# A change to a kernel

A Trainium2 kernel in raw Bass. Each change is traced through the code before it is run; then its result is given, and at the end why.

## The inputs

From the reference program:

~~~python
kernel_name = 'mk_adj_preln_d4_adj_128_13c5c0'
~~~

The reference program's inputs, by name, type and shape:

~~~text
x: float32 [32, 512, 128]
adj: float32 [512, 512]
L0_gnn_others_weight: float32 [128, 128]
L0_gnn_self_weight: float32 [128, 128]
L0_gnn_att_weight: float32 [256, 1]
L1_gnn_Wp: float32 [128, 128]
L1_gnn_bp: float32 [128]
L1_gnn_a_src: float32 [128]
L1_gnn_a_dst: float32 [128]
L1_gnn_gat_g: float32 [128]
L1_gnn_gat_b: float32 [128]
L1_gnn_eps: float32 [1]
L1_gnn_W1: float32 [128, 128]
L1_gnn_b1: float32 [128]
L1_gnn_mlp_g: float32 [128]
L1_gnn_mlp_b: float32 [128]
L1_gnn_W2: float32 [128, 128]
L1_gnn_b2: float32 [128]
L2_gnn_W: float32 [128, 128]
L2_gnn_a: float32 [256, 1]
L2_gnn_bias: float32 [128]
L3_gnn_W: float32 [2, 128, 128]
L3_gnn_e: float32 [1, 256]
L3_gnn_bias: float32 [128]
~~~

## The kernel

This version passes the check below. Parts that the changes do not touch are left out, as marked.

~~~python
from contextlib import ExitStack
import concourse.bass as bass
from concourse import mybir
P = 128
ALU = mybir.AluOpType
ACT = mybir.ActivationFunctionType
F32 = mybir.dt.float32
F32R = mybir.dt.float32r
I32 = mybir.dt.int32
AX_X = mybir.AxisListType.X
NS = 6
# ... lines 12 to 17 stand in the diff
STEPS = [
    ("load", 0, "sp"),
# ... lines 20 to 71 left out
    ("feat3", 4, "pe act dve"),
    ("agg3", 2, "pe dve"),
# ... lines 74 to 80 stand in the diff
    ("eat", 0, "dve"),
    ("ecover", 4, "pe dve"),
    ("evalue", 4, "pe dve"),
    ("emask", 0, "dve"),
    ("esoft", 0, "act dve"),
# ... lines 86 to 120 stand in the diff
    return ap.to_broadcast([ap.shape[0], P])
def repeat(ap, n):
    return ap.unsqueeze(1).to_broadcast([ap.shape[0], n, ap.shape[1]])
def gnn_kernel(nc, x, adj, Wo_d, Ws_d, att0_d, Wp_d, bp_d, asrc_d, adst_d, gatg_d, gatb_d, eps_d, W1_d, b1_d,
               mlpg_d, mlpb_d, W2_d, b2_d, Wq_d, att2_d, bias2_d, W3_d, e_d, bias3_d, out):
    B, N, F = x.shape
    T = N // P
    TG = T * G
    HALF = T // 2
    WD = F + 2
    GROUPS = B // G
    NE = e_d.shape[1]
    MB = NE // P
    assert F == P and G == 2 and T == 4 and B % G == 0 and TG * F == 1024
    ctx = ExitStack()
    with ctx:
        def sb(name, shape, dt=F32, stack=ctx):
            return stack.enter_context(nc.sbuf_tensor(name, shape, dt))
        def sem(name):
            return ctx.enter_context(nc.semaphore(name))
        ps = [ctx.enter_context(nc.psum_tensor(f"ps{i}", [P, 1024], F32)) for i in range(4)]
        ident = sb("ident", [P, P])
        ones = sb("ones", [P, P])
        minus_half = sb("minus_half", [P, TG])
        adj_top = sb("adj_top", [P, HALF, N], F32R)
        maskT = sb("maskT", [P, T, N], F32R)
# ... lines 147 to 154 left out
        Wo, Ws, W1, W2 = (sb(n, [P, F]) for n in ("Wo", "Ws", "W1", "W2"))
        W3 = sb("W3", [P, 2, F])
        wcols0 = sb("wcols0", [P, 4])
        feat1w = sb("feat1w", [P, WD])
        feat2w = sb("feat2w", [P, WD])
        pick = sb("pick", [P, P], F32R)
        bias_p = sb("bias_p", [P, WD], F32R)
        bias_1 = sb("bias_1", [P, F], F32R)
        bias_2 = sb("bias_2", [P, F], F32R)
        gat_g, gat_b, bias2, bias3 = (sb(n, [P, F]) for n in ("gat_g", "gat_b", "bias2", "bias3"))
        mlp_g, mlp_b = sb("mlp_g", [P, 1]), sb("mlp_b", [P, 1])
        X = [sb(f"X{s}", [P, TG, F]) for s in range(NS // 2)]
        low8 = sb("low8", [P, TG])
# ... lines 168 to 187 stand in the diff
        opened, home = [0] * BANKS, iter(HOMES)
        for g, name in order["pe"]:
# ... lines 190 to 218 left out
        full = [sem(f"psum_full{i}") for i in range(BANKS)]
        taken = [sem(f"psum_taken{i}") for i in range(BANKS)]
        p_full = [sem(f"matrix_full{i}") for i in range(RING)]
        sig = {n: [sem(f"{n}_{s}") for s in range(NS)] for n in (
            "result", "stored", "var", "rstd", "normed", "extent", "scaled", "hi", "lo", "range", "dexp", "by_act",
# ... lines 224 to 229 stand in the diff
            ones_r = sb("ones_r", [P, P], F32R, sc)
            WoT, WpT, WqT = (sb(n, [P, F], F32, sc) for n in ("WoT", "WpT", "WqT"))
            bprep = sb("bprep", [P, P], F32, sc)
            att0, asd, att2 = (sb(n, [P, 2], F32, sc) for n in ("att0", "asd", "att2"))
# ... lines 234 to 242 stand in the diff
            diagg = sb("diagg", [P, T, P], F32, sc)
# ... lines 244 to 269 stand in the diff
        PT = [sb(f"PT{r}", [P, T, N]) for r in range(RING)]
        with ExitStack() as sc:
            with ExitStack() as sc2:
                v3 = sb("v3", [P, T, N], F32, sc2)
                work = sb("work", [P, T, N], F32, sc2)
            upper = sb("upper", [P, T, N], F32R, sc)
            strict = sb("strict", [P, T, N], F32R, sc)
            adjn = sb("adjn", [P, T, N], F32R, sc)
            rank = sb("rank", [P, T, N], F32R, sc)
# ... lines 279 to 283 left out
            rowtot_b = sb("rowtot_b", [P, N], F32, sc)
            off_b = sb("off_b", [P, N], F32, sc)
            cntrep = sb("cntrep", [P, T, P], F32R, sc)
            below = sb("below", [P, T, NE], F32, sc)
            e255 = sb("e255", [P, 1], F32, sc)
            e_col = sb("e_col", [P, MB], F32, sc)
            e_hi = sb("e_hi", [P, MB], F32R, sc)
            e_lo = sb("e_lo", [P, MB], F32R, sc)
            m_int = sb("m_int", [P, NE], I32, sc)
            mc_int = sb("mc_int", [P, MB], I32, sc)
            m_row = sb("m_row", [P, NE], F32, sc)
            m_col = sb("m_col", [P, MB], F32, sc)
            cnt_row = sb("cnt_row", [P, T], F32, sc)
            off_col = sb("off_col", [P, T], F32, sc)
# ... lines 298 to 300 left out
            rmax = sb("rmax", [P, T], F32, sc)
            rsum = sb("rsum", [P, T], F32, sc)
# ... lines 303 to 308 stand in the diff
        LO = [low[:, :, 0:F] for low in LOW]
        LOB = [low[:, :, 0:F] for low in LOWB]
        S_SUM, S_DIF, S_Q, S_DD, S_VAR, S_MEAN, S_RSTD, S_INV, S_RS, S_A, S_B, S_Z, S_SHIFT = range(13)
# ... lines 312 to 315 left out
        nd_at = {n: k for k, n in enumerate(NORMED)}
        ATT = {"1": 0, "2": 1}
        HIS = {"a0": 0, "b0": 1, "1": 2, "3a": 3, "3b": 4, "3c": 5, "3d": 6}
# ... lines 319 to 362 stand in the diff
                nc.gpsimd.memset(ones[:], 1.0).then_inc(made["pool"], 1)
# ... lines 364 to 372 stand in the diff
                                        pattern=[[-P, T], [1, N]], channel_multiplier=-1).then_inc(made["pool"], 1)
                nc.gpsimd.affine_select(out=strict[:], in_=work1[:], compare_op=ALU.is_gt, fill=0.0, base=0,
# ... lines 375 to 404 stand in the diff
                pe.wait_ge(made["bprep"], 1)
                pe.wait_ge(made["WT"], 1)
                MM(ps[2][:, 384:386], WoT[:], att0[:], start=True, stop=True)
# ... lines 408 to 428 stand in the diff
                order = [0]
                def link(ins):
# ... lines 431 to 480 stand in the diff
                dve.wait_ge(made["gin_hi"], 1)
                for k in range(T):
                    a = V.tensor_copy(gin_hi[:, k, k * P:(k + 1) * P], diagg[:, k, :])
                link(a)
# ... lines 485 to 508 stand in the diff
            def _(sp):
                def load(u, s):
                    if u.group < NS // 2:
                        return
                    if u.group < NS:
                        sp.wait_ge(edge["done"], 1)
                    sp.wait_ge(sig["stored"][s], u.g * (16 * G) + 16)
                    for b in range(G):
                        sp.dma_start(X[s][:, b::G, :], rows_of(x, u, b)).then_inc(x_loaded[s], 16)
                def store(u, s):
                    sp.wait_ge(sig["result"][s], count(u.g, 1, 0))
# ... lines 520 to 525 left out
            def _(pe):
                T_ = nc.tensor.transpose
                def MM(o, w, m, start, stop):
                    return nc.tensor.matmul(o, w, m, start=start, stop=stop, skip_group_check=True)
                def open_tile(u, name, s, n=0):
                    slot, k = u.tile(name, n)
                    pe.wait_ge(taken[slot], k + 1)
                    return area[slot], full[slot]
                def turned(u, name, s, n):
                    slot, k = u.tile(name, n)
                    pe.wait_ge(taken[slot], k + 2)
# ... lines 537 to 665 left out
                def mlp(u, name, s, w, bias, before):
                    for b in range(G):
                        turned(u, before, s, b)
                    for h in range(2):
                        o, done = open_tile(u, name, s, h)
                        MM(o, pick[:], repeat(bias[:], 2 * G), True, False)
                        for tt in range(2):
                            for b in range(G):
# ... lines 674 to 685 stand in the diff
                    for m in range(MB):
                        for i in range(T):
                            mm = MM(o[:, m:m + 1], row_ofT[:, i, m * P:(m + 1) * P].bitcast(F32), off_col[:, i:i + 1],
# ... lines 689 to 696 stand in the diff
                            for i in range(T):
                                mm = MM(o, row_ofT[:, i, m * P:(m + 1) * P], src[:, i, :], i == 0, i == T - 1)
# ... lines 699 to 710 left out
                        o, done = open_tile(u, "eturn", s, j)
# ... lines 712 to 714 left out
                def agg3(u, s):
# ... lines 716 to 718 left out
                    for t in range(T):
# ... lines 720 to 723 left out
                        for n, (k, w, m) in enumerate(parts):
                            mm = MM(o[:, c:c + G * F], w[:, k, t * P:(t + 1) * P], m[s][:, k * G:(k + 1) * G, :],
                                    n == 0, n == len(parts) - 1)
# ... lines 727 to 733 stand in the diff
                    "norm0": lambda u, s: turn_rows(u, "norm0", s),
# ... lines 735 to 758 left out
            def _(act):
                A = nc.scalar.activation
                def filled(u, name, s, n=0):
                    slot, k = u.tile(name, n)
                    act.wait_ge(full[slot], k + 1)
                    return area[slot], taken[slot]
                def turn_rows(u, name, s):
                    for b in range(G):
# ... lines 767 to 771 left out
                        else:
                            a = A(HT[s][:, b, :], o, ACT.Relu)
# ... lines 774 to 783 stand in the diff
                    A(CS[s][:, 0, :], CF[s][:, 0:TG], ACT.Exp).then_inc(sig["by_act"][s], 1)
                def split0(u, s):
                    act.wait_ge(sig["scaled"][s], count(u.g, 2, 0))
                    A(HI[s][:], YF[s], ACT.Copy).then_inc(sig["hi"][s], 1)
                    act.wait_ge(sig["scaled"][s], count(u.g, 2, 1))
                    if u.group > 0:
                        slot, k = u.tile_of("self0", u.group - 1, 1)
                        act.wait_ge(full[slot], k + 1)
                    A(HIB[:], VA[s], ACT.Copy).then_inc(sig["hi"][s], 1)
# ... lines 793 to 822 left out
                def gin1(u, s):
                    for b in range(G):
                        o, read = filled(u, "gin1", s, b)
                        A(HT[s][:, b, :], o, ACT.Copy).then_inc(read, 1)
                def mlpa1(u, s):
                    for h in range(2):
                        o, read = filled(u, "mlpa1", s, h)
                        A(Y[s][:, 4 * h:4 * h + 4, 0:F], o.rearrange("p (r f) -> p r f", f=F), ACT.Copy).then_inc(read, 1)
                def elu2(u, s):
                    act.wait_ge(sig["gated"][s], count(u.g, 3, 2))
                    A(VA[s], YF[s], ACT.Exp).then_inc(sig["by_act"][s], 1)
                def feat3(u, s):
                    for t in range(T):
                        slot, k = u.tile("feat3", t)
# ... lines 837 to 846 stand in the diff
                        o, read = filled(u, "eedge", s, m)
                        A(at[:, m, :], o, ACT.Copy).then_inc(read, 1)
                def esoft(u, s):
# ... lines 850 to 853 left out
                def eturn(u, s):
                    for j in range(T):
                        slot, k = u.tile("eturn", j)
# ... lines 857 to 863 stand in the diff
                    "scale2": lambda u, s: normalise(u, "norm2", s, Y[s], X[s]),
                    "scale3": lambda u, s: normalise(u, "norm3", s, Y[s], X[s]),
# ... lines 866 to 886 left out
            def _(pool):
                TT, TS = nc.gpsimd.tensor_tensor, nc.gpsimd.tensor_scalar
                order = [0]
                def link(ins):
                    order[0] += 1
# ... lines 892 to 915 stand in the diff
                    def two(ap):
# ... lines 917 to 920 left out
                    TT(SM[s][:, S_B, :], SM[s][:, S_B, :], empty8[:], ALU.add).then_inc(sig["by_pool"][s], 1)
                def low0(u, s):
                    pool.wait_ge(sig["hi"][s], count(u.g, len(HIS), HIS["b0"]))
                    TT(LOB[s], VA[s], HIB[:].bitcast(F32), ALU.subtract).then_inc(sig["by_pool"][s], 1)
# ... lines 925 to 948 left out
                def link(ins):
                    order[0] += 1
                    ins.then_inc(dve_order, 1)
                    dve.wait_ge(dve_order, order[0])
                def filled(u, name, s, n=0):
                    slot, k = u.tile(name, n)
                    dve.wait_ge(full[slot], k + 1)
                    return area[slot], taken[slot]
# ... lines 957 to 1024 left out
                    dve.sem_inc(sig["scaled"][s], 1)
# ... lines 1026 to 1212 left out
                    dve.sem_inc(edge["done"], 1)
# ... lines 1214 to 1260 left out
def kernel(**inputs):
# ... lines 1262 to 1267 left out
    for name in _INS:
        a = _np.ascontiguousarray(inputs[name])
        arrays[f"in_{name}_dram"] = a
        args.append(nc.dram_tensor(f"in_{name}_dram", a.shape, _mybir.dt.from_np(a.dtype), kind="ExternalInput").ap())
    for i, (shape, dtype) in enumerate(_OUTS):
        dt = _mybir.dt.from_np(_np.dtype(dtype))
        args.append(nc.dram_tensor(f"out_{i}_dram", shape, dt, kind="ExternalOutput").ap())
# ... lines 1275 to 1278 left out
~~~

## The check

Each version is built for the chip and then run in the instruction-level simulator with its race detector on. The run must end, and the outputs must be finite and agree with the reference within bounds. A version can fail by a data race, a semaphore race, a deadlock, NaN or inf, wrong values, a read of memory that it has not written, or a refusal by the build. The simulator fills memory that was never written with NaN and refuses most reads of bytes that still belong to an earlier tile. The race detector takes semaphore waits and drains, with what follows from them, as order. Queue order serves between TensorE's matmuls and transposes, except in the row-tile case below; on another engine it does not order a compute instruction's write after an earlier compute instruction's read, whatever the distance. It also counts as data races, when nothing orders them, two engines on one PSUM bank and 32-partition quadrant, reads included; two matmuls from different row tiles of one tiling mode into one bank and quadrant; and two Pool instructions in which different Q7 cores both read or both write the same 16 partitions, the cores being counted from each operand's start partition. A wait on an engine's compute instruction covers its earlier compute instructions. Most reads of SBUF or PSUM bytes last written under another tensor's name are refused, padding included.

## Change 1, to the kernel above

~~~diff
--- before.py
+++ after.py
@@ -12,6 +12,7 @@
 G = 2
 BANKS = 8
 RING = 2
+EARLY = 2
 LN_EPS = 1e-5
 NEG = -9000000000000000.0
 TINY = 1e-30
@@ -74,7 +75,6 @@
     ("store", 0, "sp"),
 ]
 PREP = [
-    ("erank", 4, "pe act"),
     ("erow", 0, "dve"),
     ("eoffm", 1, "pe"),
     ("eedge", 4, "pe act"),
@@ -86,35 +86,34 @@
     ("eturn", 4, "pe act dve"),
 ]
 TURNS = {
-    "pe": ("ggggg0110102010g212001231424300130411003344100115152255330125202312323230203413134505010000110104114"
-           "1541424525455405025231012122234262422637667643746226377334323346434346768487866446886757578773837785"
-           "8583488488545955959959656a9a9a56a6a7979969669969766a575665a7777878777ab66b8a8ba67aa7bb8aa8bb978b89b8"
-           "ba8cba8bc89dccbdad9cb8a89dd9989caa9aaca9a9e9aacecdcdeccbecedbdcdeeb9dbddde9e9bebbbceecefbfefbffabbcd"
-           "fcfadafffdffdfcfccceccdeddccfdfdeeddffdeebefefffeebfeecdfcffbdcedfefef"),
-    "act": ("gg01102g102g0133244001120031140055110035141021230231203302211303502101001324141055441202550442530214"
-           "1521542332264247632376446227533243467336444838668763678455773635788574684847588957955598a696a66a5897"
-           "9766995a679967655976977778ab86a6b78867ab7a88ba7aa9abb8889bcabca9d8da9bca88bd989cba9a99baaaedecccecab"
-           "9ddbe9ccbdbd9cdeed9bcbeedbcbbcfefafdecfabcdeadfefdfdfccffdccecdeffdecfdfedffbeedfefbeefffbdccdecfdee"
-           "ffef"),
-    "dve": ("g021gggg1010g0g2004311210001112425300431103304101421502352021313355242023132320043113544552005001010"
-           "1140402114455125154330225014612425372224262627666334746662737372334834346673848776364588846477578887"
-           "4637855838894784565799a5998965a999a5566a5a59979966a866795a76695aa77b667787777b6a88ab6aabbb79abbb8aa7"
-           "8cbbd988a8bc8b8c8dd99ccba8add9c89bcaea9c9caa99adabcecdddecc99eeebddceeeddbba9dcea9ecbbfeecdbffbfdffb"
-           "bbefcffadeceffaffddcfcccefcfcdbdcfdceedffdddedeffeebfeefeffefcbfdcefedf"),
-    "pool": ("01201031420153240132453012015430510021421562734626237463748873386584475989a5969a6576a597ab6786787bba"
-           "bc89dac898dbace9dcaed9ebc9ebdafbcffaefdcdfcedfbefdbcefcdeffe"),
-    "sp": ("354100617228394a5b6c7d8e9fedcbaf"),
+    "pe": ("gggg0110102010g2120012314243001304110033441001151522553301252023123232302034131345050100001101041141"
+           "5414245254554050252310121222342624226376676437462263773343233464343467684878664468867575787738377858"
+           "583488488545955959959656a9a9a56a6a7979969669969766a575665a7777878777ab66b8a8ba67aa7bb8aa8bb978b89b8b"
+           "a8cba8bc89dccbdad9cb8a89dd9989caa9aaca9a9e9aacecdcdeccbecedbdcdeeb9dbddde9e9bebbbceecefbfefbffabbcdf"
+           "cfadafffdffdfcfccceccdeddccfdfdeeddffdeebefefffeebfeecdfcffbdcedfefef"),
+    "act": ("g102g102g0133244001120031140055110035141021230231203302211303502101001324141055441202550442530214152"
+           "1542332264247632376446227533243467336444838668763678455773635788574684847588957955598a696a66a5897976"
+           "6995a679967655976977778ab86a6b78867ab7a88ba7aa9abb8889bcabca9d8da9bca88bd989cba9a99baaaedecccecab9dd"
+           "be9ccbdbd9cdeed9bcbeedbcbbcfefafdecfabcdeadfefdfdfccffdccecdeffdecfdfedffbeedfefbeefffbdccdecfdeeffe"
+           "f"),
+    "dve": ("g2gggg1010g0g200431121000111242530043110330410142150235202131335524202313232004311354455200500101011"
+           "4040211445512515433022501461242537222426262766633474666273737233483434667384877636458884647757888746"
+           "37855838894784565799a5998965a999a5566a5a59979966a866795a76695aa77b667787777b6a88ab6aabbb79abbb8aa78c"
+           "bbd988a8bc8b8c8dd99ccba8add9c89bcaea9c9caa99adabcecdddecc99eeebddceeeddbba9dcea9ecbbfeecdbffbfdffbbb"
+           "efcffadeceffaffddcfcccefcfcdbdcfdceedffdddedeffeebfeefeffefcbfdcefedf"),
+    "pool": ("201031420153240132453012015430510021421562734626237463748873386584475989a5969a6576a597ab6786787bbabc"
+           "89dac898dbace9dcaed9ebc9ebdafbcffaefdcdfcedfbefdbcefcdeffe"),
+    "sp": ("3540617228394a5b6c7d8e9fedcbaf"),
 }
-HOMES = ("0123456701235647012356470351264703570357012364570123016423016420517351357642601357416012760140217634"
-         "5021756341745613745610261026103745246107361520473604752316047523041675252673041452145214567302121245"
-         "6730125647564301261275304610247530253610253610254734735476102361705243617052417053624627015301530462"
-         "7373715307416256253625037641212156043712456037601260132674501450326732514673067256174253025302536174"
-         "0253617402653165317640235417024170612470613750243750243765176502431424312431765207645207643152076431"
-         "5201576432015671453142607620531453415341762053535203542170617061706106173542062061743506742351674510"
-         "6235106325102563741072456371071030324576176032451763170245631457026270627031456702670236145614561456"
-         "1702345602137604521372137260450645137204561372041563072415630724156307241560371512541603725413760250"
-         "6254137205416451645164564372015620415370642424206153571420635714201642305710571642305716420356420356"
-         "4")
+HOMES = ("4567012356470123564703512647035703570123645701230164230164205173513576426013574160127601402176345021"
+         "7563417456137456102610261037452461073615204736047523160475230416752526730414521452145673021212456730"
+         "1256475643012612753046102475302536102536102547347354761023617052436170524170536246270153015304627373"
+         "7153074162562536250376412121560437124560376012601326745014503267325146730672561742530253025361740253"
+         "6174026531653176402354170241706124706137502437502437651765024314243124317652076452076431520764315201"
+         "5764320156714531426076205314534153417620535352035421706170617061061735420620617435067423516745106235"
+         "1063251025637410724563710710303245761760324517631702456314570262706270314567026702361456145614561702"
+         "3456021376045213721372604506451372045613720415630724156307241563072415603715125416037254137602506254"
+         "1372054164516451645643720156204153706424242061535714206357142016423057105716423057164203564203564")
 def bcast(ap, n):
     return ap.unsqueeze(2).to_broadcast([ap.shape[0], ap.shape[1], n])
 def wide(ap):
@@ -168,20 +167,21 @@
         empty8 = sb("empty8", [P, TG])
         full8 = sb("full8", [P, TG])
         share8 = sb("share8", [P, TG])
-        loaded = sem("loaded")
-        loaded_too = sem("loaded_too")
+        loaded = {n: sem("loaded_" + n) for n in ("weights", "vectors", "rest")}
         adj_loaded = sem("adj_loaded")
-        POOL_SETUP = 13
+        POOL_SETUP = 14
+        POOL_IDENT = 10
         made = {n: sem("made_" + n) for n in (
             "pool", "adjn", "maskT", "turn", "WT_ps", "WT", "rowtot", "bprep", "wvec", "gin_hi", "counts",
-            "off")}
+            "off", "off_b", "off_col", "rowtot_b", "rank")}
         edge = {n: sem("edge_" + n) for n in ("rows", "at", "masked", "exp", "soft", "hi", "done")}
         dve_order = sem("dve_order")
         act_order = sem("act_order")
         pool_order = sem("pool_order")
         order = {}
         for e, turns in TURNS.items():
-            todo = [(name for name, _, engines in steps if e in engines.split()) for steps in [STEPS] * GROUPS + [PREP]]
+            todo = [(name for name, _, engines in steps if e in engines.split())
+                    for steps in [STEPS[3:]] * EARLY + [STEPS] * (GROUPS - EARLY) + [PREP]]
             order[e] = [(int(g, GROUPS + 1), next(todo[int(g, GROUPS + 1)])) for g in turns]
         tiles_of = {name: tiles for name, tiles, _ in STEPS + PREP}
         tile_at, mat_at, mat_of = {}, {}, []
@@ -224,6 +224,30 @@
             "by_pool", "gated")}
         weigh_order = sem("weigh_order")
         x_loaded = [sem(f"x_loaded_{s}") for s in range(NS)]
+        Y, LOW, HE, LOWB, HT, HI, ST, US, CD, CF, CE, CS, MX, SM, DS, HS, SR = ([] for _ in range(17))
+        def slot_first(s):
+            with ExitStack() as sc:
+                Y.append(sb(f"Y{s}", [P, TG, WD], F32, sc))
+            LOW.append(sb(f"LOW{s}", [P, TG, WD], F32R))
+            ST.append(sb(f"ST{s}", [P, TG, 6]))
+            SM.append(sb(f"SM{s}", [P, 13, TG]))
+        def slot(s):
+            with ExitStack() as sc:
+                HE.append(sb(f"HE{s}", [P, TG, WD], F32, sc))
+            LOWB.append(sb(f"LOWB{s}", [P, TG, WD], F32R))
+            HT.append(sb(f"HT{s}", [P, G, N]))
+            HI.append(sb(f"HI{s}", [P, TG, F], F32R))
+            US.append(sb(f"US{s}", [P, TG, 4]))
+            CD.append(sb(f"CD{s}", [P, 12]))
+            CF.append(sb(f"CF{s}", [P, 2 * TG]))
+            CE.append(sb(f"CE{s}", [P, 2 * TG]))
+            CS.append(sb(f"CS{s}", [P, 2, TG], F32R))
+            MX.append(sb(f"MX{s}", [P, 8]))
+            DS.append(sb(f"DS{s}", [P, TG, 2]))
+            HS.append(sb(f"HS{s}", [P, G, 2]))
+            SR.append(sb(f"SR{s}", [P, G, F]))
+        for s in range(NS // 2):
+            slot_first(s)
         with ExitStack() as sc:
             adj_raw = sb("adj_raw", [P, T, N], F32, sc)
             work1 = sb("work1", [P, T, N], F32, sc)
@@ -234,9 +258,8 @@
             bpcol, epscol = (sb(n, [P, 1], F32, sc) for n in ("bpcol", "epscol"))
             brow = sb("brow", [P, 3, F], F32, sc)
             bhi = sb("bhi", [P, 3, F], F32R, sc)
-            blo = sb("blo", [P, 3, F], F32R, sc)
             cnt_all = sb("cnt_all", [P, T], F32, sc)
-            cnt_low = sb("cnt_low", [P, T], F32, sc)
+            cnt_half = sb("cnt_half", [P, T, 2], F32, sc)
             empty4 = sb("empty4", [P, T], F32, sc)
             asum = sb("asum", [P, 1], F32, sc)
             epsd = sb("epsd", [P, P], F32, sc)
@@ -244,26 +267,6 @@
             small = sb("small", [P, 8], F32, sc)
             wv = sb("wv", [P, 8], F32, sc)
             chi = sb("chi", [P, 1], F32R, sc)
-        Y, LOW, HE, LOWB, HT, HI, ST, US, CD, CF, CE, CS, MX, SM, DS, HS, SR = ([] for _ in range(17))
-        def slot(s):
-            with ExitStack() as sc:
-                Y.append(sb(f"Y{s}", [P, TG, WD], F32, sc))
-                HE.append(sb(f"HE{s}", [P, TG, WD], F32, sc))
-            LOW.append(sb(f"LOW{s}", [P, TG, WD], F32R))
-            LOWB.append(sb(f"LOWB{s}", [P, TG, WD], F32R))
-            HT.append(sb(f"HT{s}", [P, G, N]))
-            HI.append(sb(f"HI{s}", [P, TG, F], F32R))
-            ST.append(sb(f"ST{s}", [P, TG, 6]))
-            US.append(sb(f"US{s}", [P, TG, 4]))
-            CD.append(sb(f"CD{s}", [P, 12]))
-            CF.append(sb(f"CF{s}", [P, 2 * TG]))
-            CE.append(sb(f"CE{s}", [P, 2 * TG]))
-            CS.append(sb(f"CS{s}", [P, 2, TG], F32R))
-            MX.append(sb(f"MX{s}", [P, 8]))
-            SM.append(sb(f"SM{s}", [P, 13, TG]))
-            DS.append(sb(f"DS{s}", [P, TG, 2]))
-            HS.append(sb(f"HS{s}", [P, G, 2]))
-            SR.append(sb(f"SR{s}", [P, G, F]))
         for s in range(NS // 2):
             slot(s)
         HIB = sb("HIB", [P, TG, F], F32R)
@@ -303,6 +306,7 @@
             rinv = sb("rinv", [P, T], F32, sc)
         for s in range(NS // 2, NS):
             X.append(sb(f"X{s}", [P, TG, F]))
+            slot_first(s)
             slot(s)
         VA = [he[:, :, 0:F] for he in HE]
         YF = [y[:, :, 0:F] for y in Y]
@@ -319,44 +323,60 @@
         LOS = {"0": 0, "1": 1, "3": 2}
         def rows_of(ap, u, b):
             return ap.rearrange("b (t p) f -> b p t f", p=P)[u.all_groups(G, b)]
-        LOADS = [(Wo[:], Wo_d), (Ws[:], Ws_d), (feat1w[:, 0:F], Wp_d), (W1[:], W1_d), (W2[:], W2_d), (feat2w[:, 0:F], Wq_d),
-                 (W3[:], W3_d.rearrange("k f g -> f k g")),
-                 (att0[:, 0:1], att0_d[0:P, :]), (att0[:, 1:2], att0_d[P:2 * P, :]),
-                 (att2[:, 0:1], att2_d[0:P, :]), (att2[:, 1:2], att2_d[P:2 * P, :]),
-                 (asd[:, 0:1], asrc_d.rearrange("(p o) -> p o", o=1)),
-                 (asd[:, 1:2], adst_d.rearrange("(p o) -> p o", o=1)),
-                 (bpcol[:], bp_d.rearrange("(p o) -> p o", o=1)),
-                 (mlp_g[:], mlpg_d.rearrange("(p o) -> p o", o=1)),
-                 (mlp_b[:], mlpb_d.rearrange("(p o) -> p o", o=1)),
-                 (brow[:, 0, :], bp_d.partition_broadcast(P)),
-                 (brow[:, 1, :], b1_d.partition_broadcast(P)),
-                 (brow[:, 2, :], b2_d.partition_broadcast(P)),
-                 (gat_g[:], gatg_d.partition_broadcast(P)), (gat_b[:], gatb_d.partition_broadcast(P)),
-                 (bias2[:], bias2_d.partition_broadcast(P)), (bias3[:], bias3_d.partition_broadcast(P)),
-                 (epscol[:], eps_d.partition_broadcast(P)),
-                 (e255[:], e_d[0, NE - 1:NE].partition_broadcast(P)),
-                 *[(e_col[:, m:m + 1], e_d[0, m * P:(m + 1) * P].rearrange("(p o) -> p o", o=1))
-                   for m in range(MB)]]
+        def column(v):
+            return v.rearrange("(p o) -> p o", o=1)
+        WEIGHTS = [(Wo[:], Wo_d), (feat1w[:, 0:F], Wp_d), (feat2w[:, 0:F], Wq_d),
+                   (att0[:, 0:1], att0_d[0:P, :]), (att0[:, 1:2], att0_d[P:2 * P, :]),
+                   (asd[:, 0:1], column(asrc_d)), (asd[:, 1:2], column(adst_d)),
+                   (att2[:, 0:1], att2_d[0:P, :]), (att2[:, 1:2], att2_d[P:2 * P, :]), (bpcol[:], column(bp_d))]
+        VECTORS = [(brow[p0:p0 + 1, k, :], v.partition_broadcast(1)) for p0 in (0, 32)
+                   for k, v in enumerate((bp_d, b1_d, b2_d))] + [
+                   (epscol[:], eps_d.partition_broadcast(P)),
+                   *[(e_col[:, m:m + 1], column(e_d[0, m * P:(m + 1) * P])) for m in range(MB)]]
+        REST = [(Ws[:], Ws_d), (W1[:], W1_d), (W2[:], W2_d), (W3[:], W3_d.rearrange("k f g -> f k g")),
+                (mlp_g[:], column(mlpg_d)), (mlp_b[:], column(mlpb_d)), (e255[:], e_d[0, NE - 1:NE].partition_broadcast(P)),
+                (bias3[:], bias3_d.partition_broadcast(P)), (bias2[:], bias2_d.partition_broadcast(P)),
+                (gat_g[:], gatg_d.partition_broadcast(P)), (gat_b[:], gatb_d.partition_broadcast(P))]
+        def rstd_of(pool, link, s, inv):
+            TT, TS = nc.gpsimd.tensor_tensor, nc.gpsimd.tensor_scalar
+            sm, st = SM[s], ST[s]
+            TT(sm[:, S_DIF, :], st[:, :, 1], st[:, :, 4], ALU.subtract)
+            TT(sm[:, S_Q, :], st[:, :, 2], st[:, :, 5], ALU.add)
+            link(TT(sm[:, S_SUM, :], st[:, :, 1], st[:, :, 4], ALU.add))
+            TT(sm[:, S_DD, :], sm[:, S_DIF, :], sm[:, S_DIF, :], ALU.mult)
+            TS(sm[:, S_Q, :], sm[:, S_Q, :], 4.0 / F, 0.0 if inv else 4.0 * LN_EPS, ALU.mult, ALU.add)
+            link(TS(sm[:, S_MEAN, :], sm[:, S_SUM, :], -0.5, None, ALU.mult))
+            link(TT(sm[:, S_VAR, :], sm[:, S_Q, :], sm[:, S_DD, :], ALU.add))
+            if inv:
+                link(TT(sm[:, S_VAR, :], sm[:, S_VAR, :], sm[:, S_INV, :], ALU.mult))
+                link(TT(sm[:, S_VAR, :], sm[:, S_VAR, :], sm[:, S_INV, :], ALU.mult))
+                link(TS(sm[:, S_VAR, :], sm[:, S_VAR, :], 4.0 * LN_EPS, None, ALU.add))
+            link(TT(sm[:, S_RSTD, :], sm[:, S_VAR, :], minus_half[:], ALU.pow))
+            if inv:
+                link(TT(sm[:, S_RSTD, :], sm[:, S_RSTD, :], sm[:, S_INV, :], ALU.mult))
+            link(TS(sm[:, S_RSTD, :], sm[:, S_RSTD, :], 2.0, None, ALU.mult))
+            return TT(sm[:, S_SHIFT, :], sm[:, S_RSTD, :], sm[:, S_MEAN, :], ALU.mult)
+        def scaled(dst, src, s, func):
+            for n in range(TG):
+                a = nc.scalar.activation(dst[:, n, 0:F], src[:, n, 0:F], func, scale=SM[s][:, S_RSTD, n:n + 1],
+                                         bias=SM[s][:, S_SHIFT, n:n + 1])
+            return a
         with nc.Block() as block:
             @block.sync
             def _(sp):
                 for t in range(T):
                     sp.dma_start(adj_raw[:, t, :], adj[t * P:(t + 1) * P, :]).then_inc(adj_loaded, 16)
-                for s in range(1):
+                for s in range(NS // 2):
                     for b in range(G):
                         sp.dma_start(X[s][:, b::G, :],
                                      x.rearrange("b (t p) f -> b p t f", p=P)[s * G + b]).then_inc(x_loaded[s], 16)
-                for dst, src in LOADS[0::2]:
-                    sp.dma_start(dst, src).then_inc(loaded, 16)
-                for s in range(1, NS // 2):
-                    for b in range(G):
-                        sp.dma_start(X[s][:, b::G, :],
-                                     x.rearrange("b (t p) f -> b p t f", p=P)[s * G + b]).then_inc(x_loaded[s], 16)
+                for dst, src in REST:
+                    sp.dma_start(dst, src).then_inc(loaded["rest"], 16)
                 for s in taken:
                     sp.sem_inc(s, 1)
                 for s in sig["stored"]:
                     sp.sem_inc(s, 16)
-                sp.wait_ge(loaded, 16 * len(LOADS[0::2]))
+                sp.wait_ge(loaded["rest"], 16 * len(REST))
             @block.gpsimd
             def _(pool):
                 nc.gpsimd.memset(ident[:], 0.0).then_inc(made["pool"], 1)
@@ -364,9 +384,9 @@
                 nc.gpsimd.memset(work1[:], 1.0).then_inc(made["pool"], 1)
                 nc.gpsimd.memset(minus_half[:], -0.5).then_inc(made["pool"], 1)
                 nc.gpsimd.memset(ones_r[:].bitcast(F32), 1.0).then_inc(made["pool"], 1)
-                for bias in (bias_p, bias_1, bias_2):
-                    nc.gpsimd.memset(bias[:].bitcast(F32), 0.0).then_inc(made["pool"], 1)
-                pool.wait_ge(made["pool"], 8)
+                for zeros in (pick, bias_p, bias_1, bias_2):
+                    nc.gpsimd.memset(zeros[:].bitcast(F32), 0.0).then_inc(made["pool"], 1)
+                pool.wait_ge(made["pool"], 9)
                 nc.gpsimd.affine_select(out=ident[:], in_=ident[:], compare_op=ALU.not_equal, fill=1.0, base=0,
                                         pattern=[[-1, P]], channel_multiplier=1).then_inc(made["pool"], 1)
                 nc.gpsimd.affine_select(out=upper[:], in_=work1[:], compare_op=ALU.is_ge, fill=0.0, base=0,
@@ -375,30 +395,38 @@
                                         pattern=[[-P, T], [1, N]], channel_multiplier=-1).then_inc(made["pool"], 1)
                 nc.gpsimd.iota(m_int[:], [[1, NE]], base=0, channel_multiplier=0).then_inc(made["pool"], 1)
                 nc.gpsimd.iota(mc_int[:], [[P, MB]], base=0, channel_multiplier=1).then_inc(made["pool"], 1)
+                order = [0]
+                def link(ins):
+                    order[0] += 1
+                    ins.then_inc(pool_order, 1)
+                    pool.wait_ge(pool_order, order[0])
+                for s in range(EARLY):
+                    pool.wait_ge(sig["var"][s], 1)
+                    rstd_of(pool, link, s, False).then_inc(sig["rstd"][s], 1)
+                pool.wait_ge(loaded["rest"], 16 * len(REST))
+                nc.gpsimd.tensor_scalar(bias3[:], bias3[:], -1.0, None, ALU.add)
+                pool.sem_clear(pool_order)
             @block.tensor
             def _(pe):
                 T_, MM = nc.tensor.transpose, nc.tensor.matmul
                 pe.wait_ge(made["adjn"], 1)
-                pe.wait_ge(made["pool"], POOL_SETUP)
+                pe.wait_ge(made["pool"], POOL_IDENT)
                 for j in range(T):
                     for i in range(T):
                         o = (j % 2) * N + i * P
                         mm = T_(ps[j // 2][:, o:o + P], adjn[:, i, j * P:(j + 1) * P].bitcast(F32), ident[:])
-                mm.then_inc(made["turn"], 1)
+                    if j % 2 == 1:
+                        mm.then_inc(made["turn"], 1)
+                pe.wait_ge(loaded["weights"], 16 * len(WEIGHTS))
+                for n, w in enumerate((Wo, feat1w, feat2w)):
+                    mm = T_(ps[2][:, N + n * P:N + (n + 1) * P], w[:, 0:F], ident[:])
+                mm.then_inc(made["WT_ps"], 1)
+                pe.wait_ge(made["pool"], POOL_SETUP)
                 pe.wait_ge(made["counts"], 1)
-                for i in range(T):
-                    for k in range(T):
-                        MM(ps[2][:, 16 + i:17 + i], strict[:, k, i * P:(i + 1) * P].bitcast(F32), cnt_row[:, k:k + 1],
-                           start=(k == 0), stop=(k == T - 1))
                 for k in range(T):
                     mm = MM(ps[3][:, N:2 * N], cntrep[:, k, :], strict[:, k, :], start=(k == 0), stop=(k == T - 1))
                 mm.then_inc(made["off"], 1)
-                pe.wait_ge(loaded, 16 * len(LOADS[0::2]))
-                pe.wait_ge(loaded_too, 16 * len(LOADS[1::2]))
-                for n, w in enumerate((Wo, feat1w, feat2w)):
-                    mm = T_(ps[2][:, N + n * P:N + (n + 1) * P], w[:, 0:F], ident[:])
-                mm.then_inc(made["WT_ps"], 1)
-                pe.wait_ge(made["maskT"], 1)
+                pe.wait_ge(made["maskT"], 2)
                 for j in range(T):
                     mm = MM(ps[3][:, 0:N], ones_r[:], maskT[:, j, :], start=(j == 0), stop=(j == T - 1))
                 mm.then_inc(made["rowtot"], 1)
@@ -408,21 +436,49 @@
                 MM(ps[2][:, 386:388], WpT[:], asd[:], start=True, stop=True)
                 MM(ps[2][:, 388:390], WqT[:], att2[:], start=True, stop=True)
                 MM(ps[2][:, 390:391], bprep[:], asum[:], start=True, stop=True).then_inc(made["wvec"], 1)
+                for i in range(T):
+                    for j in range(T):
+                        mm = MM(ps[i // 2][:, (i % 2) * N:(i % 2 + 1) * N], maskT[:, j, i * P:(i + 1) * P],
+                                upper[:, j, :], start=(j == 0), stop=(j == T - 1))
+                    if i % 2 == 1:
+                        mm.then_inc(made["rank"], 1)
+                pe.wait_ge(made["off_b"], 1)
+                for i in range(T):
+                    mm = MM(ps[2][:, N + 400 + i:N + 401 + i], off_b[:, i * P:(i + 1) * P], ident[:, 0:1], start=True, stop=True)
+                mm.then_inc(made["off_col"], 1)
             @block.scalar
             def _(act):
                 A = nc.scalar.activation
-                for dst, src in LOADS[1::2]:
-                    act.dma_start(dst, src).then_inc(loaded_too, 16)
-                act.wait_ge(made["turn"], 1)
-                A(maskT[:, 0:2, :], ps[0][:].rearrange("p (a n) -> p a n", a=2), ACT.Copy)
-                A(maskT[:, 2:4, :], ps[1][:].rearrange("p (a n) -> p a n", a=2), ACT.Copy).then_inc(made["maskT"], 1)
+                for dst, src in WEIGHTS:
+                    act.dma_start(dst, src).then_inc(loaded["weights"], 16)
+                for dst, src in VECTORS:
+                    act.dma_start(dst, src).then_inc(loaded["vectors"], 16)
+                for h in range(2):
+                    act.wait_ge(made["turn"], h + 1)
+                    for k in (2 * h, 2 * h + 1):
+                        for c in range(2):
+                            n = c * (N // 2)
+                            o = (k % 2) * N + n
+                            a = A(maskT[:, k, n:n + N // 2], ps[h][:, o:o + N // 2], ACT.Copy,
+                                  accum_out=cnt_half[:, k, c:c + 1])
+                    a.then_inc(made["maskT"], 1)
                 act.wait_ge(made["WT_ps"], 1)
                 for n, w in enumerate((WoT, WpT, WqT)):
                     a = A(w[:], ps[2][:, N + n * P:N + (n + 1) * P], ACT.Copy)
                 a.then_inc(made["WT"], 1)
-                act.wait_ge(made["maskT"], 1)
+                act.wait_ge(made["off"], 1)
+                A(off_b[:], ps[3][:, N:2 * N], ACT.Copy).then_inc(made["off_b"], 1)
+                act.wait_ge(made["maskT"], 2)
                 A(gin_hi[:], maskT[:].bitcast(F32), ACT.Copy).then_inc(made["gin_hi"], 1)
-                act.wait_ge(loaded_too, 16 * len(LOADS[1::2]))
+                for s in range(EARLY):
+                    if s == 1:
+                        act.wait_ge(made["rowtot"], 1)
+                        A(rowtot_b[:], ps[3][:, 0:N], ACT.Copy)
+                        for h in range(2):
+                            act.wait_ge(made["rank"], h + 1)
+                            A(rank[:, 2 * h:2 * h + 2, :], ps[h][:].rearrange("p (a n) -> p a n", a=2), ACT.Copy)
+                    act.wait_ge(sig["rstd"][s], 1)
+                    scaled(Y[s], X[s], s, ACT.Relu).then_inc(sig["normed"][s], 1)
             @block.vector
             def _(dve):
                 V = nc.vector
@@ -431,50 +487,65 @@
                     order[0] += 1
                     ins.then_inc(dve_order, 1)
                     dve.wait_ge(dve_order, order[0])
+                def first_stats(s):
+                    dve.wait_ge(x_loaded[s], 16 * G)
+                    for n in range(TG):
+                        a = V.bn_stats(ST[s][:, n, :], X[s][:, n, :])
+                    a.then_inc(sig["var"][s], 1)
                 dve.wait_ge(adj_loaded, 16 * T)
                 V.tensor_scalar(adjn[:], adj_raw[:], 0.0, None, ALU.is_gt).then_inc(made["adjn"], 1)
-                dve.wait_ge(made["pool"], POOL_SETUP)
                 dve.wait_ge(made["adjn"], 1)
-                V.tensor_copy(m_row[:], m_int[:])
-                V.tensor_copy(m_col[:], mc_int[:])
                 link(V.reduce_sum(cnt_row[:], adjn[:].bitcast(F32), AX_X))
                 V.tensor_scalar(norow[:], cnt_row[:], 0.0, None, ALU.is_equal)
+                dve.wait_ge(made["pool"], POOL_SETUP)
                 for k in range(T):
                     a = V.tensor_scalar(cntrep[:, k, :], ones[:], cnt_row[:, k:k + 1], None, ALU.mult)
                 a.then_inc(made["counts"], 1)
+                first_stats(0)
+                dve.wait_ge(loaded["weights"], 16 * len(WEIGHTS))
+                V.tensor_tensor(asum[:], asd[:, 0:1], asd[:, 1:2], ALU.add)
+                V.tensor_scalar(bprep[:], ones[:], bpcol[:, 0:1], None, ALU.mult).then_inc(made["bprep"], 1)
                 V.tensor_copy(adj_top[:], adjn[:, 0:HALF, :].bitcast(F32))
-                dve.wait_ge(made["maskT"], 1)
+                V.tensor_copy(m_row[:], m_int[:])
+                V.tensor_copy(m_col[:], mc_int[:])
+                dve.wait_ge(made["maskT"], 2)
                 mT = maskT[:].bitcast(F32)
-                V.reduce_sum(cnt_low[:], mT[:, :, N // 2:N], AX_X)
-                link(V.reduce_sum(cnt_all[:], mT, AX_X))
+                link(V.tensor_tensor(cnt_all[:], cnt_half[:, :, 0], cnt_half[:, :, 1], ALU.add))
                 link(V.tensor_scalar(empty4[:], cnt_all[:], 0.0, None, ALU.is_equal))
                 for k in range(T):
                     V.tensor_scalar(mask0b[:, k, :], mT[:, k, N // 2:N], empty4[:, k:k + 1], None, ALU.max)
                 V.tensor_copy(empty0[:], empty4[:])
-                e4, l4 = bcast(empty4[:], G), bcast(cnt_low[:], G)
+                e4, l4 = bcast(empty4[:], G), bcast(cnt_half[:, :, 1], G)
                 v8 = [t[:].rearrange("p (k b) -> p k b", b=G) for t in (low8, empty8, full8, share8)]
                 V.tensor_copy(v8[0], l4)
                 V.tensor_copy(v8[1], e4)
                 V.tensor_scalar(v8[2], e4, -1.0, 1.0, ALU.mult, ALU.add)
                 V.tensor_scalar(v8[3], e4, 1.0 / N, None, ALU.mult)
-                dve.wait_ge(loaded, 16 * len(LOADS[0::2]))
-                dve.wait_ge(loaded_too, 16 * len(LOADS[1::2]))
-                V.tensor_scalar(bias3[:], bias3[:], -1.0, None, ALU.add)
-                V.tensor_tensor(asum[:], asd[:, 0:1], asd[:, 1:2], ALU.add)
-                V.tensor_scalar(bprep[:], ones[:], bpcol[:, 0:1], None, ALU.mult).then_inc(made["bprep"], 1)
+                first_stats(1)
+                dve.wait_ge(made["wvec"], 1)
+                V.tensor_copy(wv[:, 6:7], ps[2][:, 390:391])
+                link(V.tensor_copy(wv[:, 0:6], ps[2][:, 384:390]))
+                V.tensor_tensor(wcols0[:, 0:1], wv[:, 0:1], wv[:, 1:2], ALU.add)
+                V.tensor_copy(wcols0[:, 1:3], wv[:, 0:2])
+                V.memset(wcols0[:, 3:4], 0.0)
+                V.tensor_copy(feat1w[:, F:F + 1], wv[:, 3:4])
+                V.tensor_copy(feat1w[:, F + 1:F + 2], wv[:, 2:3])
+                V.tensor_copy(feat2w[:, F:F + 1], wv[:, 5:6])
+                V.tensor_copy(feat2w[:, F + 1:F + 2], wv[:, 4:5])
+                dve.wait_ge(loaded["vectors"], 16 * len(VECTORS))
                 V.tensor_copy(e_hi[:], e_col[:])
-                link(V.tensor_copy(bhi[:], brow[:]))
-                V.tensor_tensor(e_lo[:], e_col[:], e_hi[:].bitcast(F32), ALU.subtract)
-                V.tensor_tensor(blo[:], brow[:], bhi[:].bitcast(F32), ALU.subtract)
-                link(V.memset(pick[:].bitcast(F32), 0.0))
-                for p0, src in ((0, bhi), (32, blo)):
-                    row = slice(p0, p0 + 1)
-                    V.tensor_copy(pick[row, :], ones[row, :])
-                    V.tensor_copy(bias_p[row, 0:F], src[row, 0, :].bitcast(F32))
-                    V.tensor_copy(bias_1[row, :], src[row, 1, :].bitcast(F32))
-                    V.tensor_copy(bias_2[row, :], src[row, 2, :].bitcast(F32))
+                V.tensor_copy(bhi[32:33], brow[32:33])
+                V.tensor_copy(chi[:], wv[:, 6:7])
                 link(V.tensor_scalar(small[:, 0:1], epscol[:], 1.0, None, ALU.add))
                 link(V.tensor_scalar(epsd[:], ident[:], small[:, 0:1], None, ALU.mult))
+                V.tensor_tensor(e_lo[:], e_col[:], e_hi[:].bitcast(F32), ALU.subtract)
+                for p0 in (0, 32):
+                    V.tensor_copy(pick[p0:p0 + 1, :], ones[p0:p0 + 1, :])
+                for k, bias in enumerate((bias_p, bias_1, bias_2)):
+                    V.tensor_copy(bias[0:1, 0:F], brow[0:1, k, :])
+                    V.tensor_tensor(bias[32:33, 0:F], brow[32:33, k, :], bhi[32:33, k, :].bitcast(F32), ALU.subtract)
+                V.tensor_copy(bias_p[0:1, F + 1:F + 2], wv[0:1, 6:7])
+                V.tensor_tensor(bias_p[32:33, F + 1:F + 2], wv[32:33, 6:7], chi[32:33, :].bitcast(F32), ALU.subtract)
                 for k in range(T):
                     a = V.tensor_tensor(diagg[:, k, :], mT[:, k, k * P:(k + 1) * P], epsd[:], ALU.add)
                 link(a)
@@ -485,24 +556,8 @@
                 for k in range(T):
                     V.tensor_tensor(gin_lo[:, k, :], diagg[:, k, :], gin_hi[:, k, k * P:(k + 1) * P].bitcast(F32),
                                     ALU.subtract)
-                dve.wait_ge(made["rowtot"], 1)
-                V.tensor_copy(rowtot_b[:], ps[3][:, 0:N])
-                dve.wait_ge(made["off"], 1)
-                V.tensor_copy(off_b[:], ps[3][:, N:2 * N])
-                dve.wait_ge(made["wvec"], 1)
-                V.tensor_copy(off_col[:], ps[2][:, 16:16 + T])
-                V.tensor_copy(wv[:, 6:7], ps[2][:, 390:391])
-                link(V.tensor_copy(wv[:, 0:6], ps[2][:, 384:390]))
-                V.tensor_copy(bias_p[0:1, F + 1:F + 2], wv[0:1, 6:7])
-                link(V.tensor_copy(chi[:], wv[:, 6:7]))
-                V.tensor_tensor(bias_p[32:33, F + 1:F + 2], wv[32:33, 6:7], chi[32:33, :].bitcast(F32), ALU.subtract)
-                V.tensor_tensor(wcols0[:, 0:1], wv[:, 0:1], wv[:, 1:2], ALU.add)
-                V.tensor_copy(wcols0[:, 1:3], wv[:, 0:2])
-                V.memset(wcols0[:, 3:4], 0.0)
-                V.tensor_copy(feat1w[:, F:F + 1], wv[:, 3:4])
-                V.tensor_copy(feat1w[:, F + 1:F + 2], wv[:, 2:3])
-                V.tensor_copy(feat2w[:, F:F + 1], wv[:, 5:6])
-                V.tensor_copy(feat2w[:, F + 1:F + 2], wv[:, 4:5])
+                dve.wait_ge(made["off_col"], 1)
+                V.tensor_copy(off_col[:], ps[2][:, N + 400:N + 400 + T])
                 dve.sem_clear(dve_order)
         with nc.Block() as block:
             @block.sync
@@ -674,12 +729,6 @@
                                 c = (tt * G + b) * F
                                 mm = MM(o[:, c:c + F], blk(s, b, 2 * h + tt), w[:], False, True)
                         mm.then_inc(done, 1)
-                def erank(u, s):
-                    for i in range(T):
-                        o, done = open_tile(u, "erank", s, i)
-                        for j in range(T):
-                            mm = MM(o, maskT[:, j, i * P:(i + 1) * P], upper[:, j, :], j == 0, j == T - 1)
-                        mm.then_inc(done, 1)
                 def eoffm(u, s):
                     pe.wait_ge(edge["rows"], 1)
                     o, done = open_tile(u, "eoffm", s)
@@ -689,8 +738,6 @@
                                     i == 0, i == T - 1)
                     mm.then_inc(done, 1)
                 def eedge(u, s):
-                    for i in range(T):
-                        turned(u, "erank", s, i)
                     for t, src in enumerate((adjn, rank)):
                         for m in range(MB):
                             o, done = open_tile(u, "eedge", s, t * MB + m)
@@ -727,7 +774,7 @@
                         if t % 2 == 1:
                             mm.then_inc(done, 1)
                 run = {
-                    "erank": erank, "eoffm": eoffm, "eedge": eedge, "eturn": eturn,
+                    "eoffm": eoffm, "eedge": eedge, "eturn": eturn,
                     "ecover": lambda u, s: espread(u, "ecover", s, (at,), 1),
                     "evalue": lambda u, s: espread(u, "evalue", s, (e_at_hi, e_at_lo), 2),
                     "coef0": coef0, "coefb0": coefb0, "feat0": feat0, "agg0": agg0, "self0": self0, "gin1": gin1, "agg3": agg3,
@@ -774,10 +821,7 @@
                         a.then_inc(read, 1)
                 def normalise(u, name, s, dst, src, func=ACT.Relu):
                     act.wait_ge(sig["rstd"][s], count(u.g, NLN, ln_at[name]))
-                    for n in range(TG):
-                        a = A(dst[:, n, 0:F], src[:, n, 0:F], func, scale=SM[s][:, S_RSTD, n:n + 1],
-                              bias=SM[s][:, S_SHIFT, n:n + 1])
-                    a.then_inc(sig["normed"][s], 1)
+                    scaled(dst, src, s, func).then_inc(sig["normed"][s], 1)
                 def cmax0(u, s):
                     act.wait_ge(sig["extent"][s], count(u.g, 2, 1))
                     A(CE[s][:, 0:2 * TG], CF[s][:, 0:2 * TG], ACT.Exp)
@@ -837,10 +881,6 @@
                         act.wait_ge(full[slot], k + 1)
                         v = area[slot].rearrange("p (b c) -> p b c", b=G)
                         A(HI[s][:, t * G:(t + 1) * G, :], v[:, :, F:2 * F], ACT.Copy).then_inc(sig["hi"][s], 1)
-                def erank(u, s):
-                    for i in range(T):
-                        o, read = filled(u, "erank", s, i)
-                        A(rank[:, i, :], o, ACT.Copy).then_inc(read, 1)
                 def eedge(u, s):
                     act.wait_ge(edge["rows"], 1)
                     for m in range(MB):
@@ -857,7 +897,7 @@
                         act.wait_ge(full[slot], k + 1)
                         A(a3_hi[:, j, :], area[slot], ACT.Copy).then_inc(edge["hi"], 1)
                 run = {
-                    "erank": erank, "eedge": eedge, "esoft": esoft, "eturn": eturn,
+                    "eedge": eedge, "esoft": esoft, "eturn": eturn,
                     "cmax0": cmax0, "split0": split0, "sums2": sums2,
                     "scale0": lambda u, s: normalise(u, "norm0", s, Y[s], X[s]),
                     "scale1": lambda u, s: normalise(u, "norm1", s, Y[s], X[s]),
@@ -892,24 +932,8 @@
                     ins.then_inc(pool_order, 1)
                     pool.wait_ge(pool_order, order[0])
                 def rstd(u, name, s):
-                    sm, st = SM[s], ST[s]
                     pool.wait_ge(sig["var"][s], count(u.g, NLN, ln_at[name]))
-                    TT(sm[:, S_DIF, :], st[:, :, 1], st[:, :, 4], ALU.subtract)
-                    TT(sm[:, S_Q, :], st[:, :, 2], st[:, :, 5], ALU.add)
-                    link(TT(sm[:, S_SUM, :], st[:, :, 1], st[:, :, 4], ALU.add))
-                    TT(sm[:, S_DD, :], sm[:, S_DIF, :], sm[:, S_DIF, :], ALU.mult)
-                    TS(sm[:, S_Q, :], sm[:, S_Q, :], 4.0 / F, 0.0 if name == "gat1" else 4.0 * LN_EPS, ALU.mult, ALU.add)
-                    link(TS(sm[:, S_MEAN, :], sm[:, S_SUM, :], -0.5, None, ALU.mult))
-                    link(TT(sm[:, S_VAR, :], sm[:, S_Q, :], sm[:, S_DD, :], ALU.add))
-                    if name == "gat1":
-                        link(TT(sm[:, S_VAR, :], sm[:, S_VAR, :], sm[:, S_INV, :], ALU.mult))
-                        link(TT(sm[:, S_VAR, :], sm[:, S_VAR, :], sm[:, S_INV, :], ALU.mult))
-                        link(TS(sm[:, S_VAR, :], sm[:, S_VAR, :], 4.0 * LN_EPS, None, ALU.add))
-                    link(TT(sm[:, S_RSTD, :], sm[:, S_VAR, :], minus_half[:], ALU.pow))
-                    if name == "gat1":
-                        link(TT(sm[:, S_RSTD, :], sm[:, S_RSTD, :], sm[:, S_INV, :], ALU.mult))
-                    link(TS(sm[:, S_RSTD, :], sm[:, S_RSTD, :], 2.0, None, ALU.mult))
-                    TT(sm[:, S_SHIFT, :], sm[:, S_RSTD, :], sm[:, S_MEAN, :], ALU.mult).then_inc(sig["rstd"][s], 1)
+                    rstd_of(pool, link, s, name == "gat1").then_inc(sig["rstd"][s], 1)
                 def coefp0(u, s):
                     pool.wait_ge(sig["by_act"][s], count(u.g, 2, 0))
                     b2 = repeat(CE[s][:, 12:16], 2)
~~~

### Trace

1. Hunks in order.
- EARLY = 2 is added and "erank" leaves PREP.
- TURNS drops one 'g' from pe and act, and one '0' and one '1' from act, dve, pool and sp. HOMES drops "0123".
- Semaphores: loaded becomes weights/vectors/rest; POOL_SETUP is 14 and POOL_IDENT 10; made gains off_b, off_col, rowtot_b, rank. Groups 0 and 1 start at STEPS[3:].
- Allocation: slot_first (Y, LOW, ST, SM) moves ahead of the setup scope. blo goes, and cnt_half [P,4,2] replaces cnt_low.
- DMA lists are split, and brow is loaded on partitions 0 and 32 only. rstd_of and scaled become shared.
- Setup block: all five engines are rewritten. Rank and the first normalisation of slots 0 and 1 move here, and off_col is now computed from off_b, later in PE's order.
- Main block: erank is removed; normalise and rstd call the helpers.

2. Pool count. Memsets of ident, ones, work1, minus_half and ones_r make 5. The four `zeros` make 9, and `wait_ge(made["pool"], 9)` matches. Then ident select is 10, upper 11, strict 12, iotas 13 and 14. POOL_IDENT = 10 is met at the ident select, since an increment on a compute instruction covers the engine's earlier compute instructions. Both constants hold.

3. Turn strings. Does each drop match STEPS[3:]? sp reads "3540617228...", 30 characters, which is 16 loads and 16 stores less two. dve, pool and act each lose one turn for groups 0 and 1, and pe loses none there. That fits load, statistics (dve pool) and scale0. The entries at lines 20 and after are left out, so the slice is consistent with the strings but not printed.

4. Signal counts. Setup adds 1 to sig["var"][s], sig["rstd"][s] and sig["normed"][s] for s = 0, 1, as the skipped first step would have. Group 6 on slot 0 therefore sees unchanged totals. x_loaded[s] is waited at 16*G = 32, the full sum of two DMAs.

5. SBUF aliasing. Is Y[0] or SM[0], written in setup, over a setup temporary? slot_first(0..2) precedes adj_raw, so it is separate. Temporaries are adj_raw 8192, work1 8192, brow 1536, bhi 1536, WoT/WpT/WqT 1536, diagg 2048, and ones_r, bprep and epsd 1536, about 24.7 KB with small ones. slot(0..2) needs about 13.9 KB each, 41.5 KB, so temporaries stay inside it. Y and LOW still share bytes and HE and LOWB still share bytes, as pairs. The peak is the same sum rearranged. rank lies beside adjn and is not under v3 or work. upper is under v3, but its last reader is now in setup.

6. PSUM banks in setup. Each ps holds banks 2i and 2i+1.
- Transposes: j = 0, 1 into banks 0, 1, turn = 1; j = 2, 3 into banks 2, 3, turn = 2. act reads ps[0] after 1 while PE writes ps[1]; the banks differ.
- Weight transposes go to bank 5; act reads them after WT_ps.
- off goes to bank 7 and rowtot to bank 6. act reads bank 7 while PE may write bank 6; these are different banks.
- wvec writes columns 384..390, bank 4, and DVE reads after wvec.
- Rank matmuls go to banks 0..3. PE passed maskT >= 2, incremented after act's last read of ps[1], so the old data is consumed. act reads ps[0] after rank 1 while PE fills ps[1].
- off_col writes columns 912..915, bank 5. `wait_ge(made["WT"], 1)` already ended act's reading there. DVE waits off_col.
The Trainium skill's PSUM page asks for synchronisation by bank and quadrant; each pair meets that. Every start=True group finishes before another opens in its bank.

7. off_col value. `off_b[:, i*P:(i+1)*P]` against ident[:, 0:1] gives off_b[0, i*P+m] on partition m. off_b is equal on all partitions because cntrep is replicated, so this is the transpose wanted. The operands are fp32 on both sides.

8. Waiting cycle? act: turn 1, 2, WT_ps, off, maskT, rstd[0], rowtot, rank 1, 2, rstd[1]. PE: adjn, pool, weights, counts, maskT, bprep, WT, off_b. DVE: counts, x0, weights, bprep, maskT, var[1], wvec, vectors, gin_hi, off_col. Pool: var[0], var[1], rest. act gives WT and off_b before any rstd wait; DVE gives bprep before wvec. gin_hi is issued before act's rstd loop. No loop closes.

9. Counting by act. `accum_out=cnt_half[:, k, c:c+1]` covers columns 0..255 and 256..511 for k = 0..3. cnt_all adds both; l4 uses c = 1, exactly the former N//2:N sum. cnt_half is F32, and the activation pages allow an accumulator output with any function and PSUM input. DVE reads after maskT 2, which covers all eight instructions.

10. DVE same-engine hazards. wv: `link` on wv[:, 0:6] covers wv[:, 6:7]. e_hi, bhi[32:33] and chi are written, then two links (small, epsd), then read. epsd itself is linked before diagg. pick and bias_* are zeroed by Pool before 14, which DVE awaited; row writes follow. bhi is written and read only on partition 32, brow on 0 and 32, both loaded. Both inputs of each bias subtraction start on 32. Row 0 of each bias rounds brow on the F32R write, the value bhi held before.

11. Pool chain. S_Q, S_DIF and S_SUM precede a link; S_DD and the scaled S_Q precede the next; S_VAR, S_RSTD are linked each time. The final S_SHIFT carries the rstd increment. minus_half was waited at 9. All operands start at partition 0, so core mapping agrees. `sem_clear(pool_order)` follows a wait for its last increment, and S_SHIFT does not touch it. bias3 is altered after the full rest count.

12. Loads. WEIGHTS is awaited in full by PE and DVE, VECTORS by DVE, REST by SP and Pool. act reads X[s] through rstd, var and x_loaded, an ordered chain. epscol is read after vectors, and asd, att0, att2 and bpcol after weights.

13. PREP without erank. rank, rowtot_b, off_b and off_col are all written in setup under their own names before the second block. HOMES without its first four characters starts at bank 4, with slot counts rebuilt from the lists. The removed `turned` wait only ordered rank, now ordered by the block end.

14. Weighing: no fault is found. The riskiest new access is the rank matmuls reusing banks 0..3, closed by `pe.wait_ge(made["maskT"], 2)`. What remains is the unprinted head of STEPS and the builder's view of accum_out beside an F32R output. The forecast is that the version passes.

Verdict before the run: it passes the check (chance of passing: 81 in 100).

### Result

The version passed the check.

## Why change 1 passed

A near version failed with a data race:

~~~text
PsumBankConflict: PSUM bank conflict (core 0): DVE READ(ps2) and the earlier PE WRITE(ps2) both use PSUM bank 4, partitions 0-31, and nothing orders them: the earlier instruction is PE instruction #48 and engine DVE is only synchronized with PE instructions through #31.
Prior Instruction I-200 :  PE Matmult wait:S[made_off_b]>=1 out=[dt.float32@ps2_set+16:[[1024, 128], [1, 1]]] in=[dt.float32@ident_set:[[128, 128], [1, 1]], dt.float32@off_b_set:[[512, 128], [1, 128]]] start_tensor_calc=True stop_tensor_calc=True tile_size=(128, 128) tile_position=(0, 0) 
[cut]
~~~

From that version to this one:

~~~diff
--- before.py
+++ after.py
@@ -445,5 +445,5 @@
                 pe.wait_ge(made["off_b"], 1)
                 for i in range(T):
-                    mm = MM(ps[2][:, 16 + i:17 + i], off_b[:, i * P:(i + 1) * P], ident[:, 0:1], start=True, stop=True)
+                    mm = MM(ps[2][:, N + 400 + i:N + 401 + i], off_b[:, i * P:(i + 1) * P], ident[:, 0:1], start=True, stop=True)
                 mm.then_inc(made["off_col"], 1)
             @block.scalar
@@ -558,5 +558,5 @@
                                     ALU.subtract)
                 dve.wait_ge(made["off_col"], 1)
-                V.tensor_copy(off_col[:], ps[2][:, 16:16 + T])
+                V.tensor_copy(off_col[:], ps[2][:, N + 400:N + 400 + T])
                 dve.sem_clear(dve_order)
         with nc.Block() as block:
~~~

The easiest place to break was the moved `off_col` result. PE now issues those matmuls after the one that raises `made["wvec"]`, and that increment releases DVE's `V.tensor_copy(wv[:, 6:7], ps[2][:, 390:391])` and the copy of columns 384 to 389. Both read bank 4.

The near version put the matmuls at `ps[2][:, 16 + i:17 + i]`, also bank 4. PE waits there only for `made["off_b"]`, which act raises, so nothing orders DVE's reads against the writes. The message names PE #48 and DVE synchronised through #31. Counting printed PE instructions from 1 gives 16 + 3 + 4 + 4 + 4 = 31, the matmul raising `wvec`; 16 rank matmuls follow, and #48 is the first `off_col` matmul. The DVE read is therefore likely one of the `wv` copies.

Act's reads there ended before `pe.wait_ge(made["WT"], 1)`, and DVE reads after `dve.wait_ge(made["off_col"], 1)`. The old kernel could use columns 16 to 19 because those matmuls preceded `wvec`, which DVE awaited before reading.

The rule, two engines on one PSUM bank and quadrant even at different columns, comes from the message and the Trainium skill's PSUM page.

The trace in hindsight. Step 6 decided it: columns 912 to 915 are bank 5, `WT` had ended act's reading, and DVE waits for `off_col`. It placed the `wvec` columns in bank 4 but did not say that DVE's reads there run beside the later matmuls, which is the reason for the move. Step 14 named the rank matmuls as the riskiest access instead; their closing wait is correct. Step 3 rested on the left-out head of `STEPS`, and step 14 left open `accum_out` beside an F32R output. The pass settles both for the build and simulator; a chip run is not run.

To carry over. When a matmul is moved later in PE's order, check its PSUM bank and quadrant against every other engine's reads released by earlier matmuls, even at different columns, and find the wait that orders them.
